# A change to a kernel

A Trainium2 kernel in raw Bass. Each change is traced through the code before it is run; then its result is given, and at the end why.

## The inputs

From the reference program:

~~~python
kernel_name = 'mk_flamingo_gated_d2_seqx_r4_1cf4bb'
~~~

The reference program's inputs, by name, type and shape:

~~~text
x: float32 [16, 256, 512]
ctx_1024: float32 [16, 256, 256]
mask_BxS2_bf1: bool [16, 256]
g_xattn: float32 [2]
g_ffn: float32 [2]
L0_xattn_Wq: float32 [512, 2048]
L0_xattn_Wk: float32 [256, 1024]
L0_xattn_Wv: float32 [256, 1024]
L0_xattn_Wo: float32 [2048, 512]
L0_ffn_router_logits: float32 [512, 8]
L0_ffn_gating_einsum: float32 [8, 2, 512, 512]
L0_ffn_linear: float32 [8, 512, 512]
L0_ffn_per_expert_scale: float32 [8]
L0_ffn_router_scale: float32 [512]
L1_xattn_Wq: float32 [512, 512]
L1_xattn_bq: float32 [512]
L1_xattn_Wk: float32 [256, 512]
L1_xattn_bk: float32 [512]
L1_xattn_Wv: float32 [256, 512]
L1_xattn_bv: float32 [512]
L1_xattn_Wkv_dca: float32 [256, 1024]
L1_xattn_bkv_dca: float32 [1024]
L1_xattn_qn_w: float32 [32]
L1_xattn_qn_b: float32 [32]
L1_xattn_kn_w: float32 [32]
L1_xattn_kn_b: float32 [32]
L1_xattn_kn_dca_w: float32 [32]
L1_xattn_kn_dca_b: float32 [32]
L1_xattn_Wo: float32 [512, 512]
L1_xattn_bo: float32 [512]
L1_ffn_proj1: float32 [2048, 512]
L1_ffn_proj1_bias: float32 [2048]
L1_ffn_proj2: float32 [512, 2048]
L1_ffn_proj2_bias: float32 [512]
L1_ffn_gate_w: float32 [512, 8]
~~~

## The kernel

This version passes the check below. Parts that the changes do not touch are left out, as marked.

~~~python
from contextlib import ExitStack
from dataclasses import dataclass
import numpy as np
import concourse.bass as bass
from concourse import mybir
F32, F32R, U8, U32, I32 = mybir.dt.float32, mybir.dt.float32r, mybir.dt.uint8, mybir.dt.uint32, mybir.dt.int32
ALU = mybir.AluOpType
ACT = mybir.ActivationFunctionType
AX = mybir.AxisListType
P = 128
B, S, D, DC = 16, 256, 512, 256
TOK = B * S
# ... lines 13 to 16 left out
NHEAD1, DCA = 16, 16
HEAD_EPS = 1e-6
H1 = 2048
TILE = 256
# ... lines 21 to 45 left out
def inverse_root(eng, ops, chain, at, var, eps, tmp, y, half=None):
# ... lines 47 to 53 left out
def gated_cross_attention_and_route(nc, x_in, x_half, x_out, xt_rows, ctx_rows, x_sorted, y_sorted, table, tab_loaded, x_early, x_early_loaded, w_early_loaded, weights, slots, listed, w_gate, wkv, kv_made, kv_kept, w1, w1_ops, ident, raw_in, in_hi, in_lo, ctx_t, mask, gate, wq, wk, wv, wo,
                                    logits_w, router_scale, expert_scale, gate_ffn, identity, earlier, iotas, tag):
    HEADS = NHEAD0 // 2
    GROUPS = HEADS // 2
    TURNS = 2 * B
# ... lines 59 to 61 left out
    FC, CC = D // P, DC // P
# ... lines 63 to 65 left out
    with ExitStack() as ctx:
        def sb(name, shape, dt=F32):
            return ctx.enter_context(nc.sbuf_tensor(tag + name, shape, dt))
        def bank(name):
            return ctx.enter_context(nc.psum_tensor(tag + name, [P, 512], F32))
        def sem(name):
            used.append(nc.alloc_semaphore(tag + name))
            return used[-1]
# ... lines 74 to 90 left out
        prob = sb("prob", [P, 4, 2, S])
        pt_hi, pt_lo = sb("pt_hi", [P, 2, 2, S], F32R), sb("pt_lo", [P, 2, 2, S], F32R)
        ot_hi, ot_lo = sb("ot_hi", [P, 2, S], F32R), sb("ot_lo", [P, 2, S], F32R)
# ... lines 94 to 98 left out
        credit = sb("credit", [P, 6])
        low_bias = sb("low_bias", [P, 2, 2])
        rsum = sb("rsum", [P, 2, 2])
        rinv = sb("rinv", [P, 2, 2])
# ... lines 103 to 111 left out
        before, ones = late([P]), late([P])
# ... lines 113 to 135 left out
        ptb, avb = bank("ptb"), bank("avb")
# ... lines 137 to 146 left out
        s_ready, s_max, e_done, r_half, r_done, p_done = (
            sem("s_ready"), sem("s_max"), sem("e_done"), sem("r_half"), sem("r_done"), sem("p_done"))
        t_ready, pt_hid, pt_lod = sem("t_ready"), sem("pt_hid"), sem("pt_lod")
        av_ready, ot_hid, ot_lod = sem("av_ready"), sem("ot_hid"), sem("ot_lod")
# ... lines 151 to 197 left out
        def at(f, of):
            reg, lo, hi = f
# ... lines 200 to 207 left out
        WHEN = {"load_x": -11, "load_ctx": -11, "load_res": -2, "load_xt": -9, "keep_xt": -4, "stats": -9, "mask": -2, "xn": -7, "ctx": -8, "keep_ctx": -7,
# ... lines 209 to 212 left out
        ONLY = {"load_x": (2, B), "load_ctx": (2, B), "ctx": (0, B), "keep_ctx": (1, B), "mask": (1, TURNS), "ctx_back": (B, TURNS), "load_res": (1, TURNS), "load_xt": (B, TURNS), "keep_xt": (0, B),
                "stats": (0, B), "xn": (0, B), "x0": (0, B), "x1": (0, B)}
        FIRST, AHEAD = -9, 4
        LAST = TURNS * HEADS + 19
        def live(n, what):
            lo, hi = ONLY.get(what, (B, TURNS) if WHEN[what] > WHEN["out"] else (0, TURNS))
# ... lines 219 to 224 left out
        def head(f, u):
# ... lines 226 to 792 left out
        def _(dve):
            def low(out, raw_in, hi):
                return nc.vector.tensor_tensor(out, raw_in, hi.bitcast(F32), ALU.subtract)
            for n, (what, more) in enumerate([(o_free, 2), (s_max, 2), (pt_lod, 1), (ot_lod, 1)]):
                nc.vector.memset(credit[:, n:n + 1], 0.0).then_inc(what, more)
            for bb in range(2):
                nc.vector.memset(rsum[:, bb], 1.0).then_inc(x_stored[bb], 16)
            def split(n):
                dve.wait_ge(w_hid, n + 1)
                low(pieces[n][2], raw(n), pieces[n][1]).then_inc(w_lod, 1)
            def low_item(f, bb, use):
                dve.wait_ge(pj_hid, split_made(f, bb, use))
                low(item(bb, use)[1], item_psum(f, bb, use), item(bb, use)[0]).then_inc(pj_lod, 1)
# ... lines 806 to 848 left out
            def top(f, bb):
# ... lines 850 to 856 left out
                V.tensor_tensor(gap, best[:, :, 1], best[:, :, 0], ALU.subtract).then_inc(gap_done, 1)
# ... lines 858 to 881 left out
            def take_ranks(f, bb):
                dve.wait_ge(rk_ready, turn(f, bb, 1 - B))
                dve.nop(nofuse=True)
                V.tensor_tensor(rank, rk_out, list_start.unsqueeze(1).to_broadcast([P, QT, E]), ALU.add).then_inc(rk_taken, 1)
# ... lines 886 to 899 left out
            def keys_centered(half):
# ... lines 901 to 906 left out
                else:
                    dve.wait_ge(kv_link, 2)
                    V.tensor_tensor(of, of, kv_mean.unsqueeze(3).to_broadcast([P, CC, NHEAD1, D // NHEAD1]), ALU.add).then_inc(kv_link, 1)
# ... lines 910 to 921 left out
            def step(f, u):
                if head(f, u - 3):
                    dve.wait_ge(pt_hid, count(f, u, -2))
                    low(pt_lo[:, (u - 3) % 2], ptb[:].rearrange("p (k s) -> p k s", k=2), pt_hi[:, (u - 3) % 2]).then_inc(pt_lod, 1)
# ... lines 926 to 938 left out
                if head(f, u - 1):
                    v = u - 1
                    dve.wait_ge(e_done, count(f, v, 1))
                    nc.vector.tensor_scalar(rsafe[:, v % 2], rsum[:, v % 2], TINY, None, ALU.max).then_inc(r_half, 1)
                    dve.wait_ge(r_half, count(f, v, 1))
                    nc.vector.reciprocal(rinv[:, v % 2], rsafe[:, v % 2]).then_inc(r_done, 1)
                if head(f, u - 4):
                    dve.wait_ge(ot_hid, count(f, u, -3))
# ... lines 947 to 950 left out
                if head(f, u - 4):
                    low(ot_lo[:, (u - 4) % 2], avb[:, 0:S], ot_hi[:, (u - 4) % 2]).then_inc(ot_lod, 1)
# ... lines 953 to 985 left out
                for bb in context(f, u):
                    dve.wait_ge(c_hid, turn(f, bb, 1))
                    low(ctx_lo, ctx_raw[:], ctx_hi).then_inc(c_lod, 1)
# ... lines 989 to 1011 left out
                for m, (of, to) in enumerate(LOWS):
                    for n in prepared(f, u, 12 + m):
                        dve.wait_ge(part_hid, n * 2 + (1 if m == 0 else 2))
                        dve.nop(nofuse=True)
                        nc.vector.tensor_tensor(parts[:, of].bitcast(F32R), parts[:, of], part_hi[:, to], ALU.subtract).then_inc(part_lod, 1)
                if last_steps(f, u) in (246, 247):
                    keys_centered(last_steps(f, u) - 246)
                if last_steps(f, u) - 1 in KV_SPLIT:
                    n = KV_SPLIT[last_steps(f, u) - 1]
                    dve.wait_ge(kv_hid, n + 1)
                    low(kv_weights[n][1][:], kv_raw[n], kv_weights[n][0][:]).then_inc(kv_lod, 1)
                q = TILE_LOW.get(last_steps(f, u))
                if q is not None:
                    dve.wait_ge(tile_hid, q + 1)
                    low(in_lo[:, 1, q], tile_raw[q], in_hi[:, 1, q]).then_inc(tile_lod, 1)
# ... lines 1027 to 1077 left out
class After:
# ... lines 1079 to 1087 left out
    def hi(self, w):
# ... lines 1089 to 1092 left out
def experts(nc, x_sorted, listed, table, tab_loaded, x_early, x_early_loaded, w_early_loaded, w_gate, w_out, y_sorted, y_kept, ident, raw_in, raw_out, in_hi, in_lo, dca_hi, dca_lo, after, tag):
    FC, HC, TT = D // P, H0 // P, TILE // P
    FULL = [n % 5 != 2 for n in range(1 + PAIR_TILES + HALF_TILES)]
    ROW = [sum(FULL[1:n]) if FULL[n] else PAIR_TILES + FULL[0:n].count(False) for n in range(len(FULL))]
    LAST = len(FULL) - 1
# ... lines 1098 to 1104 left out
    with ExitStack() as ctx:
        def sb(name, shape, dt=F32):
            return ctx.enter_context(nc.sbuf_tensor(tag + name, shape, dt))
        def bank(name):
            return ctx.enter_context(nc.psum_tensor(tag + name, [P, 512], F32))
        def sem(name):
            used.append(nc.alloc_semaphore(tag + name))
            return used[-1]
# ... lines 1113 to 1120 left out
        zeros = sb("zeros", [P, TILE])
        col_mean, credit = sb("col_mean", [P, FC, NHEAD1]), sb("credit", [P, 12])
# ... lines 1123 to 1126 left out
        zeros_set = sem("zeros_set")
# ... lines 1128 to 1202 left out
        def _(pool):
            def split(n):
                b, pairs = buf(n), FULL[0:n].count(True)
                for h in range(HC):
# ... lines 1207 to 1209 left out
                    nc.gpsimd.tensor_tensor(act_hi[:, b, h], act_f[:, h], zeros[:], ALU.add).then_inc(act_hid, 1)
                    pool.wait_ge(act_hid, HC * pairs + h + 1)
                    nc.gpsimd.tensor_tensor(act_lo[:, b, h], act_f[:, h], act_hi[:, b, h].bitcast(F32), ALU.subtract).then_inc(act_lod, 1)
            nc.gpsimd.memset(zeros[:], 0.0).then_inc(zeros_set, 1)
            nc.gpsimd.memset(credit[:, 7:8], 0.0).then_inc(act_lod, HC)
            pool.wait_ge(zeros_set, 1)
# ... lines 1216 to 1298 left out
        def _(act):
            def in_high(n, q):
# ... lines 1301 to 1304 left out
                nc.scalar.copy(in_hi[:, b, q], raw_in[:, b, q]).then_inc(in_hid, 1)
            def out_high(n, q):
                b = buf(n)
                act.wait_ge(out_loaded[b], 16 * (n // 2) + 16)
                nc.scalar.copy(wo_hi[:, b, q], raw_out[:, b, q]).then_inc(out_hid, 1)
            def turned(n):
                b, s = buf(n), rows_of(n)
                for j in range(2):
                    act.wait_ge(t_ready, 2 * n + j + 1)
                    nc.scalar.copy(xt_hi[:, b, 2 * j:2 * j + 2, 0:s], tb[j][:, 0:2 * s].rearrange("p (c s) -> p c s", c=2)).then_inc(xt_hid, 1)
            def after_high(name, made):
                act.wait_ge(after_centered, made)
                nc.scalar.copy(after.hi(in_hi)[name], raw[name]).then_inc(after_hid, 1)
# ... lines 1318 to 1354 left out
            def turned_rows(n):
# ... lines 1356 to 1358 left out
                nc.scalar.copy(act_hi[:, b, :, 0:P], gb[2][:].rearrange("p (h s) -> p h s", h=HC)).then_inc(row_hid, 1)
# ... lines 1360 to 1388 left out
            nc.scalar.copy(dca_hi[:], raw["dca"]).then_inc(dca_hid, 1)
# ... lines 1390 to 1392 left out
        def _(dve):
            def low(out, raw, hi):
                return nc.vector.tensor_tensor(out, raw, hi.bitcast(F32), ALU.subtract)
            def in_low(n, q):
                b = buf(n)
                dve.wait_ge(in_hid, FC * n + q + 1)
                low(in_lo[:, b, q], raw_in[:, b, q], in_hi[:, b, q]).then_inc(in_lod, 1)
            def out_low(n, q):
                b = buf(n)
                dve.wait_ge(out_hid, FC * n + q + 1)
                low(wo_lo[:, b, q], raw_out[:, b, q], wo_hi[:, b, q]).then_inc(out_lod, 1)
            def turned(n):
                b, s = buf(n), rows_of(n)
                for j in range(2):
                    dve.wait_ge(xt_hid, 2 * n + j + 1)
                    low(xt_lo[:, b, 2 * j:2 * j + 2, 0:s], tb[j][:, 0:2 * s].rearrange("p (c s) -> p c s", c=2), xt_hi[:, b, 2 * j:2 * j + 2, 0:s]).then_inc(xt_lod, 1)
# ... lines 1409 to 1450 left out
            def turned_rows(n):
                b = buf(n)
                dve.wait_ge(row_hid, FULL[0:n + 1].count(False))
                low(act_lo[:, b, :, 0:P], gb[2][:].rearrange("p (h s) -> p h s", h=HC), act_hi[:, b, :, 0:P]).then_inc(act_lod, HC)
# ... lines 1455 to 1464 left out
            def center(name, n):
# ... lines 1466 to 1468 left out
                V.tensor_tensor(of, of, m.unsqueeze(3).to_broadcast([P, of.shape[1], NHEAD1, D // NHEAD1]), ALU.add).then_inc(after_centered, 1)
            def after_low(name, made):
                dve.wait_ge(after_hid, made)
                low(after.hi(in_lo)[name], raw[name], after.hi(in_hi)[name]).then_inc(after_lod, 1)
# ... lines 1473 to 1480 left out
            for b in range(2):
                nc.vector.memset(credit[:, 5 + b:6 + b], 0.0).then_inc(y_kept[b], 16)
            nc.vector.memset(credit[:, 1:2], 0.0).then_inc(act_done, HC)
            nc.vector.memset(credit[:, 2:3], 0.0).then_inc(xt_lod, 2)
            nc.vector.memset(credit[:, 3:4], 0.0).then_inc(y_done, 1)
            nc.vector.memset(credit[:, 4:5], 0.0).then_inc(y_ready, 2)
            nc.vector.memset(credit[:, 0:1], 0.0).then_inc(in_hid, FC)
            nc.vector.memset(credit[:, 8:9], 0.0).then_inc(in_lod, FC)
            for b in range(2):
                nc.vector.memset(credit[:, 9 + b:10 + b], 0.0).then_inc(in_loaded[b], 16)
            nc.vector.memset(credit[:, 11:12], 0.0).then_inc(x_loaded[buf(0)], 16)
# ... lines 1492 to 1506 left out
            V.tensor_tensor(raw["wq"], raw["wq"], tb[0][:].unsqueeze(1).to_broadcast([P, FC, D]), ALU.subtract).then_inc(after_centered, 1)
            after_low("wo", 3)
            dve.wait_ge(dca_hid, 1)
            low(dca_lo[:], raw["dca"], dca_hi[:]).then_inc(dca_lod, 1)
            after_low("wq", 4)
    clear(nc, used)
class Ahead:
    ORDER = (0, 1, 4, 3, 5, 2, 6)
    RING = 8
# ... lines 1516 to 1525 left out
def gated_normed_attention(nc, x_in, y_sorted, y_kept, weights, slots, x_out, x_kept, ctx_rows, kv_made, kv_kept, dca_hi, dca_lo, kv_dca, gate, ln_cols, ident, raw_in, raw_out, in_hi, in_lo, rows_next, turned, after, ahead, tag):
    FC, CC, HD = D // P, DC // P, D // NHEAD1
    SCALE = HD ** -0.5
    HG = P // HD
    GROUPS = NHEAD1 // HG
    PAIRS = 2 * GROUPS
    LOOP = 2 * PAIRS
# ... lines 1533 to 1535 left out
    with ExitStack() as ctx:
        def sb(name, shape, dt=F32):
            return ctx.enter_context(nc.sbuf_tensor(tag + name, shape, dt))
        def bank(name):
            return ctx.enter_context(nc.psum_tensor(tag + name, [P, 512], F32))
        def sem(name):
            used.append(nc.alloc_semaphore(tag + name))
            return used[-1]
        wq_hi, wkv_hi, wd_hi, wo_hi = (after.hi(in_hi)[name] for name in ("wq", "wkv", "wd", "wo"))
        wq_lo, wkv_lo, wd_lo, wo_lo = (after.hi(in_lo)[name] for name in ("wq", "wkv", "wd", "wo"))
# ... lines 1546 to 1555 left out
        prob = raw_in[:, 0].rearrange("p u (h t s) -> p u h t s", h=2, t=2)
        ot_hi, ot_lo = sb("ot_hi", [P, 2, GROUPS, S], F32R), sb("ot_lo", [P, 2, GROUPS, S], F32R)
# ... lines 1558 to 1564 left out
        rsum, rinv = sb("rsum", [P, 4, 2, 4]), sb("rinv", [P, 4, 2, 4])
        credit = sb("credit", [P, 5])
        ff_stats, ff_mv = sb("ff_stats", [P, 2, 4, 6]), sb("ff_mv", [P, 2, 4, 2])
# ... lines 1568 to 1573 stand in the diff
        ptb, avb = bank("ptb"), bank("avb")
        c_loaded, gate_done, zeroed, bias_done = sem("c_loaded"), sem("gate_done"), sem("zeroed"), sem("bias_done")
        x_loaded, x_used, y_used = [sem("x_loaded0"), sem("x_loaded1")], sem("x_used"), sem("y_used")
# ... lines 1577 to 1582 left out
        sq_done, hsum_done, head_done, scaled = sem("sq_done"), sem("hsum_done"), sem("head_done"), sem("scaled")
        res_done, ln_scaled, var_done, power_set = sem("res_done"), sem("ln_scaled"), sem("var_done"), sem("power_set")
        dca_ready, dca_taken, dca_kept, dca_loaded = sem("dca_ready"), sem("dca_taken"), [sem("dca_kept0"), sem("dca_kept1")], sem("dca_loaded")
# ... lines 1586 to 1591 stand in the diff
        consts = [(ln_sb[:], ln_cols), (gate_t[:], gate), (ahead.gate_t, ahead.gate), (ahead.b1_sb, ahead.b1)]
        dca_sb = pt[:, 0].rearrange("p (m n) k s -> p m n (k s)", m=2)
        WHEN = {}
# ... lines 1595 to 1616 left out
        plan(-5, "head", 0)
        for g in range(GROUPS):
# ... lines 1619 to 1623 left out
        FIRST, AHEAD, LAST = -13, PAIRS, B * PAIRS + 15
# ... lines 1625 to 1629 left out
        def pair(i, u):
            return not isinstance(i, int) or 0 <= LOOP * i + u < B * PAIRS
        last_room = {"o0": pj[0], "o1": pj[1]}
        ORDER = ("q0", "q1", "qk2", "v1", "v0", "qk3", "o0", "o1", "k0", "qk0", "k1", "qk1", "x0", "x1")
# ... lines 1634 to 1671 left out
        def _(sp):
            def load_x(b):
                sp.dma_start(x2[:, b % 2], x_in[b * S:(b + 1) * S, :].rearrange("(t p) d -> p t d", p=P)).then_inc(x_loaded[b % 2], 16)
            def load_ctx(b):
                sp.dma_start(ctx2[:, b % 2, :, :, DCA:].bitcast(F32), ctx_rows[b, :, :, :, DCA:]).then_inc(ctx_loaded[b % 2], 16)
            def load_dca(b):
                sp.dma_start(bkv_sb[0:DCA, 0], kv_dca[b * DCA:(b + 1) * DCA, :].rearrange("p (n d) -> p n d", n=2)).then_inc(dca_loaded, 16)
# ... lines 1679 to 1695 left out
            for b in range(2, B):
# ... lines 1697 to 1701 left out
                if b - 1 in MADE:
                    sp.wait_ge(av_ready, GROUPS * (b - 2))
                    sp.dma_start(v[:, (b - 1) % 2], kv_made[MADE.index(b - 1), 2:4].rearrange("t p d -> p t d")).then_inc(v_loaded[(b - 1) % 2], 16)
                sp.wait_ge(taken["v0"], b)
                if b == P // DCA:
                    sp.wait_ge(dca_kept[1], 16)
                load_dca(b)
                if b in MADE:
                    sp.wait_ge(ready["qk"], GROUPS * (b - 1))
# ... lines 1711 to 1720 left out
            sp.wait_ge(ready["qk"], GROUPS * (B - 1))
# ... lines 1722 to 1728 left out
        def _(pe):
# ... lines 1730 to 1733 left out
            def wait_room(i, bb, use):
# ... lines 1735 to 1738 left out
                if name[0:2] == "qk":
                    pe.wait_ge(taken["qk"], GROUPS * (2 * i + was) + int(name[2]) + 1)
                else:
# ... lines 1742 to 1748 stand in the diff
                for g in groups:
                    mm = three(out, ot_hi[:, bb % 2, g, t:t + P], ot_lo[:, bb % 2, g, t:t + P], wo_hi[:, g], wo_lo[:, g], g == 0, g == GROUPS - 1)
                if groups[-1] == GROUPS - 1:
                    mm.then_inc(ready[use], 1)
            def unit(i, bb, use, half):
# ... lines 1754 to 1759 left out
                if use[0] == "q":
                    if half == 0:
                        pe.wait_ge(taken["x1"], b + 1)
                    for c in range(half * FC // 2, (half + 1) * FC // 2):
                        mm = three(out, xt_hi[:, c, t:t + P], xt_lo[:, c, t:t + P], wq_hi[:, c], wq_lo[:, c], c == 0, c == FC - 1)
# ... lines 1765 to 1771 stand in the diff
                else:
                    w = slice(0, D) if use[0] == "k" else slice(D, 2 * D)
                    if use == "k0":
# ... lines 1775 to 1782 left out
            def turn_x(i, bb):
                pe.wait_ge(sum_done, 4 * (2 * i + bb) + 4)
                for j, use in enumerate(("x0", "x1")):
                    wait_room(i, bb, use)
                    out = room(use)[:].rearrange("p (c s) -> p c s", c=2)
                    for c in range(2):
                        for t in range(2):
                            mm = nc.tensor.transpose(out[:, c, t * P:(t + 1) * P], x2[:, bb % 2, t, (2 * j + c) * P:(2 * j + c + 1) * P], ident[:])
                    mm.then_inc(ready[use], 1)
            def turn_qk(i, bb, g):
                pe.wait_ge(scaled, GROUPS * (2 * i + bb) + g + 1)
                wait_room(i, bb, f"qk{g}")
                out = room(f"qk{g}")
                for r in range(4):
                    mm = nc.tensor.transpose(out[:, r * P:(r + 1) * P], nrm[:, bb % 2, r, g * P:(g + 1) * P], ident[:])
                mm.then_inc(ready["qk"], 1)
            def scores(i, n):
                g, first = divmod(n, 2)
                if first == 0:
                    pe.wait_ge(taken["qk"], 2 * GROUPS * i + g + 1)
                pe.wait_ge(e_done, LOOP * i + n + 1)
                for t in range(2):
                    for j in range(2):
                        at = (2 * first + j) * HD
                        mm = nc.tensor.matmul(sc[:, n % 2, j, t * S:(t + 1) * S], qk[at:at + HD, g % 2, t * P:(t + 1) * P],
                                              qk[at:at + HD, g % 2, S:], start=True, stop=True)
# ... lines 1809 to 1815 stand in the diff
                    for t in range(2):
                        mm = nc.tensor.transpose(out[:, k, t * P:(t + 1) * P], prob[:, n % 4, j, t, k * P:(k + 1) * P], ident[:])
                mm.then_inc(t_ready, 1)
            def values(i, g):
# ... lines 1820 to 1833 stand in the diff
                    for c in range(CC):
                        mm = three(sc[:, m, n], dca_hi[:, c, m * P:(m + 1) * P], dca_lo[:, c, m * P:(m + 1) * P],
                                   wd_hi[:, c, n * D:(n + 1) * D], wd_lo[:, c, n * D:(n + 1) * D], c == 0, c == CC - 1)
                    mm.then_inc(dca_ready, 1)
            def turn_ahead(m):
                pe.wait_ge(ff_xn, 1)
                pe.wait_ge(e_done, B * PAIRS + m + 1)
                for j in range(2):
                    c = 2 * m + j
                    for t in range(4):
                        mm = nc.tensor.transpose(sc[:, m, j, t * P:(t + 1) * P], ahead.xn[:, t, c * P:(c + 1) * P], ident[:])
                    mm.then_inc(ff_turned, 1)
            project_dca(0)
            def step(i, u):
                if u == -1:
                    pe.wait_ge(dca_taken, 4)
                past = LOOP * i + u - (B * PAIRS - 1)
# ... lines 1851 to 1853 left out
                if u % 2:
                    early()
                    if past == 0:
                        turn_ahead(0)
                else:
                    if pair(i, u + 1):
                        scores(i, u + 1)
                    turned_qk()
                if pair(i, u - 2):
                    turn_p(i, u - 2, 0)
                if past == 0:
                    last_out(i, (u - 2) // PAIRS, "o0", [0, 1])
                if past == 1:
                    turn_ahead(1)
                if past == 2:
                    last_out(i, u // PAIRS - 1, "o0", [2])
                if u % 2:
                    turned_qk()
                    if pair(i, u + 1):
# ... lines 1873 to 1893 left out
        def _(act):
# ... lines 1895 to 1897 left out
            def split_ahead(half):
# ... lines 1899 to 1901 left out
                nc.scalar.copy(ahead.w2_hi[:, rows], ff_raw[:, rows]).then_inc(ff_hid, 1)
            def turned_ahead(c):
                act.wait_ge(ff_turned, c + 1)
                nc.scalar.copy(ahead.xt_hi[:, c], sc[:, c // 2, c % 2]).then_inc(ff_xt_hid, 1)
            def exps(i, n, j):
                p, s = prob[:, n % 4], sc[:, n % 2]
                if j == 0:
                    act.wait_ge(s_bias, LOOP * i + n + 1)
                    nc.scalar.activation(p[:, :, :, 0:DCA], p[:, :, :, 0:DCA], ACT.Exp).then_inc(d_done, 1)
                for t in range(2):
                    e = nc.scalar.activation(p[:, j, t, DCA:], s[:, j, t * S + DCA:(t + 1) * S], ACT.Exp, bias=nmax[:, n % 2, 1, 2 * j + t:2 * j + t + 1],
                                             accum_out=rsum[:, n % 4, 1, 2 * j + t:2 * j + t + 1])
                if j == 1:
                    e.then_inc(e_done, 1)
            def copy_pt(i, n, j):
                act.wait_ge(t_ready, 2 * (LOOP * i + n) + j + 1)
                if LOOP * i + n == 0 and j == 0:
                    for m in range(2):
                        act.wait_ge(dca_kept[m], 16)
                nc.scalar.copy(pt[:, n // 2 % 2, 2 * (n % 2) + j], ptb[:].rearrange("p (k s) -> p k s", k=2)).then_inc(pt_done, 1)
            def queries_and_keys(i, u):
                for bb, g in due(i, u, "qk"):
                    act.wait_ge(ready["qk"], GROUPS * (2 * i + bb) + g + 1)
                    of = room(f"qk{g}")
                    for n, cols in enumerate((slice(0, S), slice(S, S + DCA), slice(S + DCA, 2 * S))):
                        l = nc.scalar.activation(qk[:, g % 2, cols], of[:, cols], ACT.Identity, bias=ln_sb[:, 2 * n + 1:2 * n + 2], scale=ln_sb[:, 2 * n:2 * n + 1])
                    l.then_inc(taken["qk"], 1)
            def step(i, u):
# ... lines 1930 to 1936 left out
                if pair(i, u):
                    exps(i, u, 0)
                if u % 2 == 0:
                    queries_and_keys(i, u)
                    if pair(i, u - 2):
                        copy_pt(i, u - 2, 0)
# ... lines 1943 to 1949 stand in the diff
                    if pair(i, u):
                        exps(i, u, 1)
                    if pair(i, u - 2):
                        copy_pt(i, u - 2, 0)
                    queries_and_keys(i, u)
                if pair(i, u - 2):
                    copy_pt(i, u - 2, 1)
                for bb, in due(i, u, "turn"):
                    for j, use in enumerate(("x0", "x1")):
# ... lines 1959 to 1964 stand in the diff
                    for c in range(2 * past, 2 * past + 2):
                        turned_ahead(c)
                for bb, t in due(i, u, "store"):
                    b = 2 * i + bb
                    act.wait_ge(taken[f"o{t}"], b + 1)
                    act.dma_start(x_out[bass.ds(b * S + t * P, P), :], x_sb[:, bb % 2, t]).then_inc(x_kept[bb % 2], 16)
            all_steps(act, step)
        @block.gpsimd
# ... lines 1973 to 1978 stand in the diff
                    for half in range(2):
                        pool.wait_ge(y_kept[half], 16 * ((1 + PAIR_TILES + HALF_TILES) // 2) + 16)
                if n == 0 and b:
# ... lines 1982 to 1984 left out
                                        in_offset=bass.IndirectOffsetOnAxis(ap=slots[:, 4 * b + n:4 * b + n + 1], axis=0)).then_inc(y_loaded[n], 16)
            for n in range(4):
                gather(0, 0, n)
# ... lines 1988 to 2002 stand in the diff
                    if b == 0:
                        pool.wait_ge(power_set, 1)
                    nc.gpsimd.tensor_scalar(var[:], mv[:, :, 1], LN_EPS, None, ALU.add).then_inc(var_done, 1)
                    pool.wait_ge(var_done, b + 1)
                    T(rstd[:], var[:], power[:, 0:2], ALU.pow).then_inc(root_done, 1)
                for bb, g in due(i, u, "scale"):
                    pool.wait_ge(head_done, ROOT * (2 * i + bb + 1))
                    x = nrm[:, bb % 2, :, g * P:(g + 1) * P].rearrange("p r (h c) -> p r h c", h=HG)
                    r = hrstd[:, bb % 2].rearrange("p (r h) -> p r h", r=4)[:, :, g * HG:(g + 1) * HG].unsqueeze(3).to_broadcast([P, 4, HG, HD])
                    T(x, x, r, ALU.mult).then_inc(scaled, 1)
                if LOOP * i + u - (B * PAIRS - 1) in (-6, -4):
                    n = (-4, -6).index(LOOP * i + u - (B * PAIRS - 1))
                    pool.wait_ge(ff_stat, (6, 3)[n])
                    T(ff_rstd[:, n], ff_var[:, n], power[:], ALU.pow).then_inc(ff_root, 1)
                for bb, t in due(i, u, "res"):
# ... lines 2018 to 2021 left out
                    l = T(x_sb[:, bb % 2, t], x2[:, bb % 2, t], bo_sb, ALU.add)
# ... lines 2023 to 2028 left out
        def _(dve):
            V = nc.vector
            def low(out, raw_in, hi):
                return V.tensor_tensor(out, raw_in, hi.bitcast(F32), ALU.subtract)
            V.memset(ctx2[:, :, :, :, 0:DCA].bitcast(F32), 0.0).then_inc(zeroed, 1)
            V.memset(credit[:, 0:1], 0.0).then_inc(x_kept[0], 32)
# ... lines 2035 to 2041 stand in the diff
                of = rows.rearrange("p a (h c) -> p a h c", h=NHEAD1)
                if n:
                    dve.wait_ge(bk_link, 3 * n)
                V.tensor_reduce(m, of, AX.X, ALU.add).then_inc(bk_link, 1)
                dve.wait_ge(bk_link, 3 * n + 1)
                V.tensor_scalar(m, m, -1.0 / HD, None, ALU.mult).then_inc(bk_link, 1)
                dve.wait_ge(bk_link, 3 * n + 2)
                V.tensor_tensor(of, of, m.unsqueeze(3).to_broadcast([P, rows.shape[1], NHEAD1, HD]), ALU.add).then_inc(bk_link, 1)
            def prepare_keys():
# ... lines 2051 to 2053 left out
                for n in range(2):
                    dve.wait_ge(dca_ready, n + 1)
                    l = V.tensor_tensor(bkv_sb[0:DCA, 0, n], sc[0:DCA, 0, n], bd_sb[0:DCA, n], ALU.add)
                l.then_inc(dca_first, 1)
            def prepare_queries():
# ... lines 2059 to 2061 left out
                V.tensor_scalar(bq_mean[:], bq_mean[:], -1.0 / HD, None, ALU.mult).then_inc(bq_link, 1)
                dve.wait_ge(bq_link, 2)
                V.tensor_tensor(rows, rows, bq_mean[:].unsqueeze(2).to_broadcast([P, NHEAD1, HD]), ALU.add).then_inc(bq_link, 1)
# ... lines 2065 to 2144 left out
            def low_ahead(half):
                rows = slice(2 * half, 2 * half + 2)
                dve.wait_ge(ff_hid, half + 1)
                low(ahead.w2_lo[:, rows], ff_raw[:, rows], ahead.w2_hi[:, rows]).then_inc(ff_lod, 1)
            def normalize_ahead(n, part):
# ... lines 2150 to 2164 left out
                else:
                    dve.wait_ge(ff_root, (2, 1)[n])
                    if n == 0:
                        dve.wait_ge(ready["qk"], GROUPS * B)
                    for t in range(4):
                        l = V.tensor_scalar(to[:, t], x[:, t], ff_mv[:, n, t, 0:1], ff_rstd[:, n, t:t + 1], ALU.subtract, ALU.mult)
                    l.then_inc(ff_xn, 1)
            def turned_low_ahead(c):
                dve.wait_ge(ff_xt_hid, c + 1)
                low(ahead.xt_lo[:, c], sc[:, c // 2, c % 2], ahead.xt_hi[:, c]).then_inc(ff_lod, 1)
            def step(i, u):
                if u == FIRST:
                    prepare_keys()
                if u == FIRST + 2:
# ... lines 2179 to 2189 left out
                if pair(i, u - 1):
                    n = u - 1
                    dve.wait_ge(d_done, LOOP * i + n + 1)
                    V.tensor_reduce(rsum[:, n % 4, 0], prob[:, n % 4, :, :, 0:DCA].rearrange("p h t s -> p (h t) s"), AX.X, ALU.add).then_inc(d_summed, 1)
# ... lines 2194 to 2199 left out
                    take(0, 0, "k1")
                for bb, in due(i, u, "stats"):
                    statistics(i, bb)
# ... lines 2203 to 2208 stand in the diff
                for bb, use in due(i, u, "take_late"):
                    if 2 * i + bb:
                        take(i, bb, use)
                links(i, u, 3)
                for bb, in due(i, u - 1, "turn"):
                    b = 2 * i + bb
                    for j, use in enumerate(("x0", "x1")):
                        dve.wait_ge(xt_hid, 2 * b + j + 1)
                        low(xt_lo[:, 2 * j:2 * j + 2], room(use)[:].rearrange("p (c s) -> p c s", c=2), xt_hi[:, 2 * j:2 * j + 2]).then_inc(taken[use], 1)
# ... lines 2218 to 2226 left out
                if pair(i, u + 1):
                    n = u + 1
                    N = LOOP * i + n
                    dve.wait_ge(s_ready, N + 1)
                    s = sc[:, n % 2].rearrange("p h (t s) -> p (h t) s", t=2)
                    V.tensor_reduce(nmax[:, n % 2, 0], s[:, :, 0:DCA], AX.X, ALU.max, negate=True).then_inc(s_max, 1)
                    V.tensor_reduce(nmax[:, n % 2, 1], s[:, :, DCA:], AX.X, ALU.max, negate=True)
                    dve.wait_ge(s_max, N + 1)
                    V.tensor_tensor(prob[:, n % 4, :, :, 0:DCA].rearrange("p h t s -> p (h t) s"), s[:, :, 0:DCA],
# ... lines 2236 to 2246 stand in the diff
                    normalize_ahead(0, past + 6)
                if past in (-4, -3):
                    low_ahead(past + 4)
                if past == -2:
                    normalize_ahead(0, 2)
                if past == -1:
                    normalize_ahead(1, 2)
                if past in (1, 2):
                    for c in range(2 * past - 2, 2 * past):
# ... lines 2256 to 2258 left out
def feed_forward(nc, x_in, x_out, x_kept, w1_ops, w2, b2, ident, raw_in, in_hi, in_lo, dca_hi, dca_lo, rows_next, turned, ahead, tag):
    CH = 512
    FC, TC, HC = D // P, CH // P, H1 // P
    JC, PAIRS = HC // 2, TOK // (2 * CH)
    RING, N = Ahead.RING, len(Ahead.ORDER)
    ALL = N * JC * PAIRS
    used = list(x_kept)
    with ExitStack() as ctx:
        def sb(name, shape, dt=F32):
            return ctx.enter_context(nc.sbuf_tensor(tag + name, shape, dt))
        def sem(name):
            used.append(nc.alloc_semaphore(tag + name))
            return used[-1]
# ... lines 2272 to 2278 left out
        credit = sb("credit", [P, 2])
# ... lines 2280 to 2284 left out
        h_hi, h_lo = ([first.rearrange("p c s -> p (c s)"), more[:, 0], more[:, 1]] for first, more in ((dca_hi, h_more_hi), (dca_lo, h_more_lo)))
# ... lines 2286 to 2382 left out
        def _(pe):
# ... lines 2384 to 2423 left out
            def product(p, j, i):
# ... lines 2425 to 2437 left out
                hi, lo = ahead.ring_hi(n % RING), ahead.ring_lo(n % RING)
# ... lines 2439 to 2441 left out
            def out(p, half, k):
# ... lines 2443 to 2448 left out
                hi, lo = w2_of(tile)
# ... lines 2450 to 2489 left out
        def _(act):
            def split(m):
                act.wait_ge(w_loaded, 32 * m)
                nc.scalar.copy(w2_hi[:, m - 1], w2_raw).then_inc(w_hid, 1)
            def snap(g):
                act.wait_ge(p_ready, N * g + 1)
                if g:
                    act.wait_ge(gelu_done, 4 * g)
                nc.scalar.copy(part[0], lw[:, BANK[0]]).then_inc(snapped, 1)
# ... lines 2499 to 2506 left out
            def high(p, half, k, of):
# ... lines 2508 to 2514 left out
                nc.scalar.copy(h_hi[h % 3], of).then_inc(h_hid, 1)
# ... lines 2516 to 2524 left out
            def first(p, c):
# ... lines 2526 to 2528 left out
                nc.scalar.copy((b11_raw + b21_raw)[c], lw[:, c]).then_inc(raw_kept, 1)
                nc.scalar.copy(x_hi[c // 2][:, c % 2], lw[:, c]).then_inc(first_hid, 1)
            def op_high(p, i):
                of = lw if p else ob
                for c in range(2):
# ... lines 2534 to 2539 left out
                    nc.scalar.copy(x_hi[i][:, c], raw).then_inc(op_hid, 1)
            for c in range(2):
                nc.scalar.copy(b11_raw[c], lw[:, c]).then_inc(raw_kept, 1)
# ... lines 2543 to 2568 left out
        def _(pool):
            T = nc.gpsimd.tensor_tensor
            nc.gpsimd.memset(power[:], -0.5).then_inc(power_set, 1)
            pool.wait_ge(power_set, 1)
            def low_op(p, i):
                for c in range(2):
                    pool.wait_ge(op_hid, 10 * p + {T1: 5, T3: 7, T4: 9}[i] + c)
                    T(x_lo[i][:, c], raw_of[i][c], x_hi[i][:, c].bitcast(F32), ALU.subtract).then_inc(op_lod_pool, 1)
# ... lines 2577 to 2583 left out
            def root(n):
                pool.wait_ge(link_done, 3 * n + 3)
                T(rstd[:], var[:], power[:], ALU.pow).then_inc(root_done, 1)
            def split(m):
# ... lines 2588 to 2591 left out
                T(w2_lo[:, m - 1], w2_raw, w2_hi[:, m - 1].bitcast(F32), ALU.subtract).then_inc(w_lod, 1)
# ... lines 2593 to 2608 left out
        def _(dve):
            V = nc.vector
            def low(out, raw_in, hi):
                return V.tensor_tensor(out, raw_in, hi.bitcast(F32), ALU.subtract)
# ... lines 2613 to 2629 left out
            def low_op(p, i):
                of = lw if p else ob
                for c in range(2):
# ... lines 2633 to 2638 left out
                    low(x_lo[i][:, c], raw, x_hi[i][:, c]).then_inc(op_lod, 1)
            def low_first(p, c):
                dve.wait_ge(first_hid, 4 * p + c + 1)
                low(x_lo[c // 2][:, c % 2], lw[:, c], x_hi[c // 2][:, c % 2]).then_inc(first_lod, 1)
            def low_h(p, half, k, of):
                h = HC * (2 * p + half) + k
                dve.wait_ge(h_hid, h + 1)
                low(h_lo[h % 3], of, h_hi[h % 3]).then_inc(h_lod, 1)
            def add(g, to, product, more):
                V.tensor_tensor(to, lw[:, BANK[product]], more, ALU.add).then_inc(added, 1)
            def hidden(p, j):
                g = JC * p + j
                dve.wait_ge(snapped, g + 1)
                dve.wait_ge(p_ready, N * g + 2)
                add(g, part[3], B21, part[0])
                dve.wait_ge(p_ready, N * g + 3)
                dve.wait_ge(added, ADDS * g + 1)
                add(g, part[0], T2, part[0])
                dve.wait_ge(p_ready, N * g + 5)
# ... lines 2658 to 2665 left out
                dve.wait_ge(p_ready, N * g + 6)
                add(g, part[2], T4, part[2])
                dve.wait_ge(p_ready, N * g + 7)
# ... lines 2669 to 2747 left out
def program(nc, a, out):
# ... lines 2749 to 2762 left out
    with ExitStack() as ctx:
        weights = ctx.enter_context(nc.sbuf_tensor("weights", [P, TOPK * TOK // P], F32))
        slots = ctx.enter_context(nc.sbuf_tensor("slots", [P, TOPK * TOK // P], I32))
        ident = ctx.enter_context(nc.sbuf_tensor("ident", [P, P], F32))
# ... lines 2767 to 2770 left out
        raw_in = ctx.enter_context(nc.sbuf_tensor("raw_in", [P, 2, D // P, 2 * H0], F32))
# ... lines 2772 to 2775 left out
        after = After(by_row(a["wq1"]), by_row(a["wkv1"]), by_row(a["wkv_dca"]), by_row(a["wo1"]), a["bq1"], a["bkv1"], a["bkv_dca"], a["bo1"], a["dca_t"])
# ... lines 2777 to 2781 left out
        with nc.sbuf_tensor("raw_out", [P, 2, D // P, D], F32) as raw_out:
# ... lines 2783 to 2832 left out
~~~

## The check

Each version is built for the chip and then run in the instruction-level simulator with its race detector on. The run must end, and the outputs must be finite and agree with the reference within bounds. A version can fail by a data race, a semaphore race, a deadlock, NaN or inf, wrong values, a read of memory that it has not written, or a refusal by the build. The simulator fills memory that was never written with NaN and refuses most reads of bytes that still belong to an earlier tile.

## Change 1, to the kernel above

~~~diff
--- before.py
+++ after.py
@@ -1568,6 +1568,7 @@
         ff_var, ff_rstd = sb("ff_var", [P, 2, 4]), sb("ff_rstd", [P, 2, 4])
         between = sb("between", [P, 40])
         pt = sb("pt", [P, 2, HG, 2, S])
+        inv_f, ot_f, ratio, zeros = sb("inv_f", [P, S]), sb("ot_f", [P, S]), sb("ratio", [P, 4, 4]), sb("zeros", [P, S])
         ff_raw = x2.rearrange("p b t d -> p (b t) d")
         sc = turned.rearrange("p (a b) s -> p a b s", a=2)
         pj = [bank("pj0"), bank("pj1")]
@@ -1586,6 +1587,7 @@
         s_ready, s_max, s_bias, d_done, d_summed, e_done, r_done, p_done = (
             sem("s_ready"), sem("s_max"), sem("s_bias"), sem("d_done"), sem("d_summed"), sem("e_done"), sem("r_done"), sem("p_done"))
         t_ready, pt_done, av_ready, ot_hid, ot_lod = sem("t_ready"), sem("pt_done"), sem("av_ready"), sem("ot_hid"), sem("ot_lod")
+        ratio_done, inv_done, ot_done, zeros_set = sem("ratio_done"), sem("inv_done"), sem("ot_done"), sem("zeros_set")
         ff_loaded, ff_x_loaded, ring_loaded = sem("ff_loaded"), [sem("ff_x_loaded0"), sem("ff_x_loaded1")], sem("ring_loaded")
         ff_hid, ff_lod, ff_stat, ff_root, ff_xn = sem("ff_hid"), sem("ff_lod"), sem("ff_stat"), sem("ff_root"), sem("ff_xn")
         ff_turned, ff_xt_hid = sem("ff_turned"), sem("ff_xt_hid")
@@ -1742,7 +1744,7 @@
                     pe.wait_ge(taken[name], 2 * i + was + 1)
             def last_out(i, bb, use, groups):
                 out, t = last_room[use][:], int(use[1]) * P
-                pe.wait_ge(ot_lod, GROUPS * (B - 1) + groups[-1] + 2)
+                pe.wait_ge(ot_lod, GROUPS * (B - 1) + groups[-1] + 1)
                 if groups[0] == 0:
                     pe.wait_ge(taken["o1"], B - 1)
                     pe.wait_ge(taken["qk"], GROUPS * B)
@@ -1765,7 +1767,7 @@
                     last = half == 1
                 elif use[0] == "o":
                     if half == 0:
-                        pe.wait_ge(ot_lod, GROUPS * (b + 1) + 1)
+                        pe.wait_ge(ot_lod, GROUPS * (b + 1))
                     for g in range(half * GROUPS // 2, (half + 1) * GROUPS // 2):
                         mm = three(out, ot_hi[:, bb % 2, g, t:t + P], ot_lo[:, bb % 2, g, t:t + P], wo_hi[:, g], wo_lo[:, g], g == 0, g == GROUPS - 1)
                     last = half == 1
@@ -1809,7 +1811,8 @@
                 mm.then_inc(s_ready, 1)
             def turn_p(i, n, j):
                 head = 2 * (LOOP * i + n) + j
-                pe.wait_ge(p_done, head + 1)
+                if j == 0:
+                    pe.wait_ge(p_done, LOOP * i + n + 1)
                 pe.wait_ge(pt_done, head + 1)
                 out = ptb[:].rearrange("p (k s) -> p k s", k=2)
                 for k in range(2):
@@ -1820,14 +1823,19 @@
                 group = 2 * GROUPS * i + g
                 bb, at = divmod(g, GROUPS)
                 pe.wait_ge(pt_done, HG * group + HG + 1)
-                pe.wait_ge(ot_lod, group + 1)
+                pe.wait_ge(ot_done, group + 1)
                 if at == 0:
                     pe.wait_ge(taken["v0"], 2 * i + bb + 1)
                     pe.wait_ge(taken["v1"], 2 * i + bb + 1)
                 for k in range(2):
                     for j in range(HG):
                         h = at * HG + j
-                        mm = nc.tensor.matmul(avb[j * HD:(j + 1) * HD, 0:S], v[:, bb % 2, k, h * HD:(h + 1) * HD], pt[:, g % 2, j, k], start=k == 0, stop=k == 1)
+                        nc.tensor.matmul(avb[j * HD:(j + 1) * HD, 0:S], v[:, bb % 2, k, h * HD:(h + 1) * HD], pt[:, g % 2, j, k], start=k == 0, stop=k == 1)
+                first = 2 * (g % 2)
+                for t in range(2):
+                    for j in range(HG):
+                        at = 2 * (j % 2) + t
+                        mm = nc.tensor.matmul(avb[j * HD:(j + 1) * HD, S + t * P:S + (t + 1) * P], rinv[:, first + j // 2, 1, at:at + 1].to_broadcast([P, HD]), ident[:], start=True, stop=True)
                 mm.then_inc(av_ready, 1)
             def project_dca(m):
                 for n in range(2):
@@ -1943,7 +1951,7 @@
                     if pair(i, u - 4):
                         g = (u - 4) // 2
                         act.wait_ge(av_ready, 2 * GROUPS * i + g + 1)
-                        nc.scalar.copy(ot_hi[:, g // GROUPS % 2, g % GROUPS], avb[:, 0:S]).then_inc(ot_hid, 1)
+                        nc.scalar.copy(inv_f[:], avb[:, S:]).then_inc(inv_done, 1)
                     if pair(i, u):
                         exps(i, u, 1)
                 else:
@@ -1959,6 +1967,9 @@
                         act.wait_ge(ready[use], 2 * i + bb + 1)
                         nc.scalar.copy(xt_hi[:, 2 * j:2 * j + 2], room(use)[:].rearrange("p (c s) -> p c s", c=2)).then_inc(xt_hid, 1)
                 past = LOOP * i + u - (B * PAIRS - 1)
+                if past == 3:
+                    act.wait_ge(ot_done, GROUPS * B + 1)
+                    nc.scalar.copy(ot_hi[:, (B - 1) % 2, GROUPS - 1], ot_f[:]).then_inc(ot_hid, 1)
                 if past in (-5, -4):
                     split_ahead(past + 5)
                 if past in (0, 1):
@@ -1973,6 +1984,13 @@
         def _(pool):
             T = nc.gpsimd.tensor_tensor
             nc.gpsimd.memset(power[:], -0.5).then_inc(power_set, 1)
+            def split_out(i, g):
+                N = 2 * GROUPS * i + g
+                hi, lo = (w[:, g // GROUPS % 2, g % GROUPS] for w in (ot_hi, ot_lo))
+                pool.wait_ge(ot_done, N + 2)
+                T(hi, ot_f[:], zeros[:], ALU.add).then_inc(ot_hid, 1)
+                pool.wait_ge(ot_hid, N + 1)
+                T(lo, ot_f[:], hi.bitcast(F32), ALU.subtract).then_inc(ot_lod, 1)
             def gather(i, bb, n):
                 b = 2 * i + bb
                 if n == b == 0:
@@ -1988,15 +2006,20 @@
             def step(i, u):
                 for bb, n in due(i, u, "gather"):
                     gather(i, bb, n)
+                if u == FIRST:
+                    nc.gpsimd.memset(zeros[:], 0.0).then_inc(zeros_set, 1)
                 if u == -2:
                     pool.wait_ge(bias_done, 1)
+                    pool.wait_ge(zeros_set, 1)
+                if u % 2 and pair(i, u - 5) and pair(i, u - 3):
+                    split_out(i, (u - 5) // 2)
                 if pair(i, u - 1):
                     n = u - 1
                     pool.wait_ge(r_done, LOOP * i + n + 1)
-                    p, r = prob[:, n % 4], rinv[:, n % 4]
-                    T(p[:, :, :, 0:DCA], p[:, :, :, 0:DCA], r[:, 0].rearrange("p (h t) -> p h t", h=2).unsqueeze(3).to_broadcast([P, 2, 2, DCA]), ALU.mult)
-                    for j in range(2):
-                        T(p[:, j, :, DCA:], p[:, j, :, DCA:], r[:, 1, 2 * j:2 * j + 2].unsqueeze(2).to_broadcast([P, 2, S - DCA]), ALU.mult).then_inc(p_done, 1)
+                    p, r = prob[:, n % 4], ratio[:, n % 4]
+                    T(r, rsum[:, n % 4, 1], rinv[:, n % 4, 0], ALU.mult).then_inc(ratio_done, 1)
+                    pool.wait_ge(ratio_done, LOOP * i + n + 1)
+                    T(p[:, :, :, 0:DCA], p[:, :, :, 0:DCA], r.rearrange("p (h t) -> p h t", h=2).unsqueeze(3).to_broadcast([P, 2, 2, DCA]), ALU.mult).then_inc(p_done, 1)
                 for bb, in due(i, u, "root"):
                     b = 2 * i + bb
                     pool.wait_ge(stat_done, 2 * b + 2)
@@ -2035,7 +2058,7 @@
             V.memset(credit[:, 1:2], 0.0).then_inc(x_kept[1], 32)
             V.memset(credit[:, 2:3], 0.0).then_inc(e_done, 2)
             V.memset(credit[:, 3:4], 0.0).then_inc(pt_done, 1)
-            V.memset(credit[:, 4:5], 0.0).then_inc(ot_lod, 1)
+            V.memset(credit[:, 4:5], 0.0).then_inc(ot_done, 1)
             V.memset(hsum[:], 0.0).then_inc(hsum_done, 1)
             def center_keys(rows, n):
                 m = bk_mean[:, 0:rows.shape[1]]
@@ -2203,6 +2226,8 @@
                 if pair(i, u - 1):
                     dve.wait_ge(e_done, LOOP * i + n + 3)
                     dve.wait_ge(d_summed, LOOP * i + n + 1)
+                    if pair(i, n - 4):
+                        dve.wait_ge(av_ready, 2 * GROUPS * i + (n - 4) // 2 + 1)
                     V.reciprocal(rinv[:, n % 4], rsum[:, n % 4]).then_inc(r_done, 1)
                 for bb, in due(i, u, "stats"):
                     aggregate(i, bb)
@@ -2236,11 +2261,16 @@
                                     nmax[:, n % 2, 0].unsqueeze(2).to_broadcast([P, 4, DCA]), ALU.add).then_inc(s_bias, 1)
                 if u % 2 == 0 and pair(i, u - 4):
                     g = (u - 4) // 2
-                    dve.wait_ge(ot_hid, 2 * GROUPS * i + g + 1)
-                    low(ot_lo[:, g // GROUPS % 2, g % GROUPS], avb[:, 0:S], ot_hi[:, g // GROUPS % 2, g % GROUPS]).then_inc(ot_lod, 1)
+                    if pair(i, u - 6):
+                        dve.wait_ge(ot_lod, 2 * GROUPS * i + g)
+                    dve.wait_ge(inv_done, 2 * GROUPS * i + g + 1)
+                    V.tensor_tensor(ot_f[:], avb[:, 0:S], inv_f[:], ALU.mult).then_inc(ot_done, 1)
                 if u in (-7, -3):
                     take_dca((u + 7) // 4)
                 past = LOOP * i + u - (B * PAIRS - 1)
+                if past == 3:
+                    dve.wait_ge(ot_hid, GROUPS * B)
+                    low(ot_lo[:, (B - 1) % 2, GROUPS - 1], ot_f[:], ot_hi[:, (B - 1) % 2, GROUPS - 1]).then_inc(ot_lod, 1)
                 if past in (-8, -7):
                     normalize_ahead(1, past + 8)
                 if past in (-6, -5):
~~~

### Trace

1. Inventory in diff order.
- Adds `inv_f`, `ot_f`, `zeros` ([P, 256] fp32) and `ratio` [P, 4, 4]; adds semaphores `ratio_done`, `inv_done`, `ot_done`, `zeros_set`.
- PE: the two `ot_lod` waits drop their +1. `turn_p` waits `p_done` once per pair. `values` waits `ot_done` and adds eight matmuls of `rinv` against `ident` into `avb[:, S:]`.
- ACT: copies `avb[:, S:]` to `inv_f`; at `past == 3` it makes the last `ot_hi`.
- Pool: new `split_out`, a `zeros` memset, and `ratio` replacing the normalisation of the wide part.
- DVE: the credit moves to `ot_done`; an `av_ready` wait precedes the reciprocal; the product goes to `ot_f`; the last `ot_lo` is made at `past == 3`.

2. Constants: HD = 32, HG = 4, GROUPS = 4, PAIRS = 8, LOOP = 16, so there are 128 pairs and 64 groups. Group g holds pairs 2g and 2g+1. The new SBUF is 3 × 1024 + 64 = 3136 bytes per partition. Most allocations are left out, so the total cannot be formed, and neither can the semaphore total.

3. Is the algebra the same? Before, the result was e1/rsum1 on the wide part and e0/rsum0 on the first 16 columns. Now the wide part stays e1, and the narrow part becomes e0·`rsum[..,1]`·`rinv[..,0]`. Multiplying the value product by 1/rsum1 gives both original terms. Scores were shifted by their maximum, so `rsum` stays moderate and nothing overflows. The result agrees up to rounding.

4. Does the broadcast matmul put the inverse in the right place? `lhsT` is `rinv[:, first + j // 2, 1, at:at + 1].to_broadcast([P, HD])` and the moving operand is `ident[:]`. Output row m, column n is rinv[n] for every m. Head j of group g lies in pair 2g + j//2, whose slot is 2(g%2) + j//2, matching `first`. The stored column is 2(j%2)+t, as `accum_out` writes it. For g=3, j=3, t=1: slot 3, column 3, partitions 96 to 127, columns 384 to 511. `avb[:, 0:S]` has its heads on the same partitions. Both operands are fp32 in SBUF, and the output stays inside one bank.

5. Do the added `start=True` matmuls damage the value sums? The Trainium skill's PSUM page says the first matmul flag clears written bits over the bank and quadrant, not data. All k=0 and k=1 products are issued before the `for t` loop, and matmuls complete in program order. No later accumulation uses the cleared bits, so the sums survive. `mm` is the last new matmul, so `av_ready` covers everything.

6. `avb` is read by two engines. ACT waits `av_ready` ≥ g+1, reads the upper half and increments `inv_done`. DVE waits `inv_done` ≥ g+1 before reading the lower half, so the reads do not overlap. PE needs `ot_done` ≥ g+1 for the next write: the credit gives 1 and products 0..g-1 give g. The same chain protects `inv_f`, because ACT's overwrite for g follows `values(g)`, which follows DVE's product g-1.

7. Is `ot_f` overwritten under the Pool? DVE for g waits `ot_lod` ≥ g if `pair(i, u - 6)`. At u=4 there is no wait and no earlier reader. Pool at u=5 waits `ot_done` ≥ 2, makes hi, waits `ot_hid` ≥ 1 and makes lo. DVE at u=6 needs `ot_lod` ≥ 1. In a later trip (i ≥ 1) at u=8, g=2: the wait is 8i+2, and Pool's u=7 equivalent, u=23 of the previous trip, has g=9, whose lo is number 8(i-1)+10 = 8i+2. These agree. At u=21 Pool has g=8, slot parity 0 and group index 0, which is group 8(i+1).

8. The tail. Group 62 is split at u=129 (pairs 124 and 126 exist). Group 63 would be u=131, where `pair(i, u - 3)` asks for pair 128 and fails. At u=130, `past` is 3: ACT copies `inv_f`, then waits `ot_done` ≥ 65. DVE waits `ot_lod` ≥ 63, writes `ot_f` (count 65), then waits `ot_hid` ≥ 64. Pool gave 63 and ACT gives one. DVE then makes the 64th `ot_lod`. No group is doubled or missed.

9. Mixed incrementers on `ot_hid`: can ACT's increment satisfy Pool's wait for 63? ACT needs `ot_done` 65, which follows DVE's `ot_lod` ≥ 63 wait, which follows Pool's lo for group 62 and hence its wait. DVE's own `ot_lod` increment also comes after that 63. Both counts are ordered.

10. Buffers read later than before. `rinv` is now read by PE. DVE for n waits `av_ready` ≥ 8i + (n-4)//2 + 1: n=4 and n=5 need 1, n=8 needs 3, n=127 needs 62. In a trip, u=8, n=7 gives 8i+2, the group of pair 16i+3. `rsum[..,1]` is now read by Pool: `ratio` precedes `p_done`, `turn_p`, `t_ready` and ACT's `copy_pt` for that pair at step n+2, while ACT overwrites the slot at step n+4. `ratio` reuse is covered by `r_done`, which now follows `av_ready` of the group four pairs back.

11. Does `turn_p` see the raw exponentials complete? DVE's reciprocal waits `e_done` ≥ n+3, with credit 2; `r_done` leads to Pool and `p_done` n+1. PE waits that at j=0, and j=1 comes later on the same queue. `p_done` has one increment per pair and the new wait counts pairs. No other `p_done` wait is printed.

12. Deadlock. The new reciprocal wait at u=9 needs `values(2)`, which DVE's old work at step 8 already required. PE's output unit for a batch needs group 4b+3. DVE makes its product at step 8b+10, and Pool splits it near the start of step 8b+11, after step 8b+10's multiply. `last_out` for [0, 1] at u=127 needs 62, made by Pool at u=127 from DVE's step 126, whose scores PE issued at step 126. [2] at u=129 needs 63, from DVE step 128, and `turn_ahead(1)` at 128 precedes it. The due tables and some Pool "res" waits are left out; the printed waits form no cycle.

13. `ot_hi` and `ot_lo` reuse: Pool's write follows `ot_done`, `inv_done`, `av_ready` of the same group, hence every earlier PE read on that in-order queue, including batch b-2's output units.

14. Operands: Pool touches only SBUF. The fp32-plus-zero write to an F32R tile is the form `act_hi` uses in `experts`, and hi is read back by `bitcast(F32)`. `zeros` is set at `FIRST` and waited for at u=-2, before u=5. No unwritten read appears.

15. Weighing: no printed line yields a fault. The riskiest new access is PE's late read of `rinv`, closed by `dve.wait_ge(av_ready, 2 * GROUPS * i + (n - 4) // 2 + 1)`. What remains is space and the unseen schedule tables. The forecast is a pass.

Verdict before the run: it passes the check (chance of passing: 84 in 100).

### Result

The version passed the check. It also gave the right result on a Trainium2 chip.

## Why change 1 passed

A near version failed with a data race:

~~~text
RaceCondition: Single-core race (core 0)
WRITE(d_zeros) without proper synchronization with prior op READ(e_y_sb) that updates y_kept1 to 336, but this WRITE only waited on y_kept1 >= 320. The prior op is SDMA packets on HWDGE queue of SP (qSPDynamicHW) engines 0,1,2,3,4,5,6,7,8,9,10,11,12,13,14,15 (#428 on engine 0).
[cut]
~~~

From that version to this one:

~~~diff
--- before.py
+++ after.py
@@ -1985,5 +1985,4 @@
             T = nc.gpsimd.tensor_tensor
             nc.gpsimd.memset(power[:], -0.5).then_inc(power_set, 1)
-            nc.gpsimd.memset(zeros[:], 0.0).then_inc(zeros_set, 1)
             def split_out(i, g):
                 N = 2 * GROUPS * i + g
@@ -2008,4 +2007,6 @@
                 for bb, n in due(i, u, "gather"):
                     gather(i, bb, n)
+                if u == FIRST:
+                    nc.gpsimd.memset(zeros[:], 0.0).then_inc(zeros_set, 1)
                 if u == -2:
                     pool.wait_ge(bias_done, 1)
~~~

The new tile most exposed by its first write is `zeros`. It comes from `nc.sbuf_tensor` under an `ExitStack`, so its bytes can be ones that an earlier stage gave back. The message shows that they are: `WRITE(d_zeros)` meets `READ(e_y_sb)`, a store on the SP queue that brings `y_kept1` to 336, while the write was ordered only behind 320.

In the near version the memset stood straight after the `power` memset at the head of the Pool program, before any wait there on `y_kept`. Here it stands under `if u == FIRST:` in `step`. The calls `for n in range(4): gather(0, 0, n)` come earlier on Pool, and the first of them runs `pool.wait_ge(y_kept[half], 16 * ((1 + PAIR_TILES + HALF_TILES) // 2) + 16)` for both halves. The memset therefore issues after the last expert stores have finished reading.

The deciding rule, from the message, is that an engine may write reused bytes only once it is ordered after the completion of the DMA that reads them, here by a wait for its full count. The DMA page agrees that only the full increment shows completion. The constants behind 336 are not printed. Readers of `zeros` stay covered by `pool.wait_ge(zeros_set, 1)` at `u == -2`.

The trace in hindsight. The forecast was right. Steps 6 to 9 decided most of it, and their counts recompute: `ot_done` 65, `ot_lod` 63 and `ot_hid` 64 at the tail. Step 14 tested `zeros` only for being set before its readers. It never tested the memset against the earlier stage's stores, which is where the near version raced. Step 15 named the late read of `rinv` as riskiest instead. Steps 12 and 13 rested on left-out schedule tables and step 2 left space open; the pass settles deadlock, buffer reuse and space for this build.

To carry over. When a stage gains a scratch tile whose bytes may have belonged to an earlier stage, find the first write and check that it is ordered after that stage's last DMA on those bytes, for instance by a wait before it on the same queue, as here, or through a chain of waits from another engine, even for a constant fill.
